# A change to a kernel

A Trainium2 kernel in raw Bass. Each change is traced through the code before it is run; then its result is given, and at the end why.

## The inputs

From the reference program:

~~~python
kernel_name = 'mk_gnn_ffn_d4_gnn_r64_41c606'
~~~

The reference program's inputs, by name, type and shape:

~~~text
x: float32 [128, 512]
src: int32 [2048]
dst: int32 [2048]
edge_weight: float32 [2048]
L0_gnn_emb_1: float32 [512, 128]
L0_gnn_emb_2: float32 [512, 128]
L0_gnn_alpha_p: float32 [1]
L0_gnn_beta_p: float32 [1]
L0_ffn_Wg: float32 [512, 8]
L0_ffn_W1: float32 [8, 512, 1024]
L0_ffn_b1: float32 [8, 1024]
L0_ffn_W2: float32 [8, 1024, 512]
L0_ffn_b2: float32 [8, 512]
L1_gnn_eps: float32 []
L1_gnn_W1: float32 [512, 512]
L1_gnn_b1: float32 [512]
L1_gnn_W2: float32 [512, 512]
L1_gnn_b2: float32 [512]
L1_gnn_gamma: float32 [512]
L1_gnn_beta: float32 [512]
L1_ffn_Wr: float32 [512, 8]
L1_ffn_br: float32 [8]
L1_ffn_W1: float32 [8, 512, 32]
L1_ffn_b1: float32 [8, 32]
L1_ffn_W2: float32 [8, 32, 512]
L1_ffn_b2: float32 [8, 512]
L2_gnn_gate_W: float32 [512, 4]
L2_gnn_gate_b: float32 [4]
L2_gnn_Wl: float32 [4, 2, 512, 512]
L2_gnn_bl: float32 [4, 2, 512]
L2_gnn_Wr: float32 [4, 2, 512, 512]
L2_ffn_rw: float32 [7, 512]
L2_ffn_rb: float32 [7]
L2_ffn_w1: float32 [8, 512, 2048]
L2_ffn_b1: float32 [8, 2048]
L2_ffn_w2: float32 [8, 2048, 512]
L2_ffn_b2: float32 [8, 512]
L3_gnn_Wq: float32 [512, 512]
L3_gnn_Wk: float32 [512, 512]
L3_gnn_Wv: float32 [512, 512]
L3_gnn_Wo: float32 [512, 512]
L3_gnn_ln1_g: float32 [512]
L3_gnn_ln1_b: float32 [512]
L3_gnn_ln2_g: float32 [512]
L3_gnn_ln2_b: float32 [512]
L3_gnn_W1: float32 [512, 32]
L3_gnn_b1: float32 [32]
L3_gnn_W2: float32 [32, 512]
L3_gnn_b2: float32 [512]
L3_ffn_gate_w: float32 [8, 512]
L3_ffn_w1: float32 [8, 1024, 512]
L3_ffn_w2: float32 [8, 512, 1024]
L3_ffn_sg_gate: float32 [1024, 512]
L3_ffn_sg_up: float32 [1024, 512]
L3_ffn_sg_down: float32 [512, 1024]
~~~

## The kernel

This version passes the check below. Parts that the changes do not touch are left out, as marked.

~~~python
from contextlib import ExitStack
import concourse.bass as bass
from concourse import mybir
P = 128
D = 512
KC = D // P
NE = 2048
EC = NE // P
RAW_SLOTS = 8
SPLIT_SLOTS = 4
HOTS = 5
SIM_AT = 10
AHEAD = 2
E8 = 8
E4 = 4
HEADS = 8
DK = D // HEADS
# ... lines 18 to 25 left out
AX_X = mybir.AxisListType.X
G_L0F = 0
G_L1G = G_L0F + 32
G_L2G = G_L1G + 2
G_L2F = G_L2G + 16
G_L3G = G_L2F + 64
G_L3F = G_L3G + 4
# ... lines 33 to 52 left out
BL_COL = 2048
# ... lines 54 to 60 left out
def rounded(g):
    if blocked(g):
        return BLOCKED.index(g), 4
    return g - sum(b < g for b in BLOCKED), 4 if g >= G_L3F else 8
def arrived(g):
# ... lines 66 to 78 stand in the diff
}
def nth(stage, tag):
    return STAGES[stage].index(tag) + 1
def at(count, per, it):
    return count if it is None else count + per * it
def gnn_ffn_kernel(nc, A, out):
    with ExitStack() as ctx:
# ... lines 86 to 90 left out
        def sm(name):
            if name not in named:
                named[name] = ctx.enter_context(nc.semaphore("s_" + name))
            return named[name]
# ... lines 95 to 97 left out
        X = sb("X", [P, D])
        XN = sb("XN", [P, D])
        XT = sb("XT", [P, KC, P])
        x_hi = sb("x_hi", [P, KC, P], F32R)
        x_lo = sb("x_lo", [P, KC, P], F32R)
        h = sb("h", [P, 2, D])
        hT_hi = sb("hT_hi", [P, 2, KC, P], F32R)
# ... lines 105 to 108 left out
        scratch = sb("scratch", [P, 4 * D])
        affine = sb("affine", [P, 4, D])
        side = sb("side", [P, KC, 256])
# ... lines 112 to 119 left out
        c_ds = sb("c_ds", [P, P])
# ... lines 121 to 130 left out
        wg2 = sb("wg2", [P, KC, E4])
# ... lines 132 to 141 left out
        row = sb("row", [P, 8, E8])
        st = sb("st", [P, 6])
        mv = sb("mv", [P, 2])
        rstd = sb("rstd", [P, 2])
        mhalf = sb("mhalf", [P, 1])
        half = sb("half", [16, 2])
# ... lines 148 to 153 stand in the diff
        y = [bank("y0"), bank("y1")]
        wt = [bank("wt0"), bank("wt1")]
        ms = bank("ms")
        landed = [sm(f"landed{i}") for i in range(RAW_SLOTS)]
        w_hi_ready = sm("w_hi_ready")
# ... lines 159 to 186 left out
        def _(sp):
            sp.dma_start(X[:], A["x"]).then_inc(sm("x_in"), 16)
# ... lines 189 to 191 left out
            def small(dst, src, sem):
                sp.dma_start(dst, src).then_inc(sm(sem), 16)
            def early_loads(g):
# ... lines 195 to 205 left out
                if g == RAW_SLOTS:
                    small(wr1[:], A["L1_ffn_Wr"].rearrange("(c p) n -> p c n", p=P), "routers_in")
                    small(wg2[:], A["L2_gnn_gate_W"].rearrange("(c p) n -> p c n", p=P), "routers_in")
                    small(rbias[:, 0, :], A["L1_ffn_br"].partition_broadcast(P), "rbias_in")
                    small(rbias[:, 1, 0:E4], A["L2_gnn_gate_b"].partition_broadcast(P), "rbias_in")
                    small(rbias[:, 2, 0:7], A["L2_ffn_rb"].partition_broadcast(P), "rbias_in")
                    for i, name in enumerate(("L1_gnn_b1", "L1_gnn_b2")):
                        small(brow[32 * i:32 * i + 1, :], A[name].rearrange("(a n) -> a n", a=1), "brow_in")
# ... lines 214 to 219 stand in the diff
                if it is None and g <= RAW_SLOTS:
                    early_loads(g)
                if g >= RAW_SLOTS or it is not None:
                    sp.wait_ge(w_lo_ready, at(4 * (g - RAW_SLOTS + 1), 32, it))
                if blocked(g):
                    for q in range(4):
                        dst = raw[32 * q:32 * q + 32, g % RAW_SLOTS].rearrange("j c n -> j (c n)")
                        sp.dma_start(dst.rearrange("j (b m) -> j b m", m=P), source[q]).then_inc(
# ... lines 228 to 273 left out
            sp.dma_start(out, X[:]).then_inc(sm("out_written"), 16)
            sp.wait_ge(sm("out_written"), 16)
        @block.gpsimd
        def _(pool):
            n = [0]
            def link(ins):
                n[0] += 1
                ins.then_inc(sm("pool_link"), 1)
                pool.wait_ge(sm("pool_link"), n[0])
# ... lines 283 to 288 left out
            def inv_std(tag):
                pool.wait_ge(sm("var"), nth("var", tag))
                link(pool.tensor_scalar(rstd[:, 0:1], mv[:, 1:2], LN_EPS, None, ALU.add))
                pool.tensor_tensor(rstd[:, 1:2], rstd[:, 0:1], mhalf[:], ALU.pow).then_inc(sm("rstd"), 1)
# ... lines 293 to 311 left out
        def _(act):
            def small(dst, src, sem):
                act.dma_start(dst, src).then_inc(sm(sem), 16)
# ... lines 315 to 324 left out
            def round_chunk(g, it=None, also=None):
                if g >= CHUNKS or blocked(g):
                    return
                if g >= SPLIT_SLOTS or it is not None:
                    act.wait_ge(chunk_done, at(g - SPLIT_SLOTS + 1, 8, it))
                if turned(g):
                    for q in range(4):
                        act.wait_ge(w_turned, at(4 * TURNED.index(g) + q + 1, 16, it))
                        act.activation(w_hi[:, g % SPLIT_SLOTS, q], wt[q % 2][:], ACT.Copy).then_inc(w_hi_ready, 1)
                        if also is not None:
                            round_block(also, q, it)
                else:
                    act.wait_ge(landed[g % RAW_SLOTS], at(arrived(g), 16, it))
                    act.activation(w_hi[:, g % SPLIT_SLOTS], raw[:, g % RAW_SLOTS], ACT.Copy).then_inc(w_hi_ready, 4)
            def round_x(tag, plain):
                act.wait_ge(sm("xt"), nth("xt", tag))
                act.activation(x_hi[:], tp[:].rearrange("p (c n) -> p c n", n=P), ACT.Copy).then_inc(sm("xhi"), 1)
                if plain:
                    act.wait_ge(sm("xlo"), nth("xlo", tag))
                    act.activation(XT[:], tp[:].rearrange("p (c n) -> p c n", n=P), ACT.Copy).then_inc(
                        sm("xt32"), 1)
            def round_turned(ready, bank_ap, dst, done):
                act.wait_ge(sm(ready), 1)
                act.activation(dst, bank_ap[:].rearrange("p (c n) -> p c n", n=P), ACT.Copy).then_inc(sm(done), 1)
            def pipeline(pipe, after0):
                def select(q, it=None):
                    e = q // (pipe.U // 2)
                    src = sel_all[:, e] if it is None else sel_all[:].rearrange("p e n -> p (e n)")[
                        :, bass.ds((e + (4 // pipe.U) * it) * P, P)]
                    act.activation(sel[:, q % 2], src.bitcast(F32), ACT.Copy).then_inc(sel_ready, 1)
                def step(s, it=None):
# ... lines 356 to 363 left out
                    else:
# ... lines 365 to 369 left out
                        if s < pipe.n:
                            act.wait_ge(chunk_done, at(pipe.chunk(s) + 1, 8, it))
                            act.activation(h[:, s % 2], pre[s % 2][:], pipe.act).then_inc(h_ready, 1)
# ... lines 373 to 378 left out
                def high_turned(s, it=None):
                    act.wait_ge(h_turned, at(pipe.turned + s, 4, it))
                    act.activation(hT_hi[:, (s - 1) % 2], tp[:].rearrange("p (c n) -> p c n", n=P),
                                   ACT.Copy).then_inc(hT_hi_ready, 1)
                def lead_step(s, g, also):
# ... lines 384 to 388 left out
                    act.activation(h[:, s % 2], pre[s % 2][:], pipe.act).then_inc(sm("gate_ready"), 1)
# ... lines 390 to 402 left out
            def exp_logits(tag, E):
                act.wait_ge(sm("max"), nth("max", tag))
                act.activation(row[:, 1, 0:E], row[:, 0, 0:E], ACT.Exp, bias=row[:, 7, 0:1],
                               accum_out=row[:, 7, 1:2]).then_inc(sm("exp"), 1)
            def halve_bias(cols, raw_cols):
                act.activation(bias_hl[:, cols], scratch[0:16, raw_cols], ACT.Copy).then_inc(sm("bias_hi"), 1)
                act.activation(scratch[0:16, raw_cols], scratch[0:16, raw_cols], ACT.Copy,
                               scale=half[:, 0:1]).then_inc(sm("bias_hi"), 1)
            act.wait_ge(sm("xt"), nth("xt", "l0g"))
            act.activation(XT[:], tp[:].rearrange("p (c n) -> p c n", n=P), ACT.Copy).then_inc(sm("xt32"), 1)
            act.wait_ge(sm("scal_in"), 48)
            act.activation(ab[:], scal[:, 0:2], ACT.Exp).then_inc(sm("ab"), 1)
            act.wait_ge(sm("sel_raw"), 1)
            act.activation(sel_all[:].rearrange("p e n -> p (e n)"), sel_raw, ACT.Copy).then_inc(sm("sel_all"), 1)
            act.wait_ge(sm("sel_all"), 1)
            act.wait_ge(sm("l0g_x12"), 1)
            act.activation(h[:, 0, 0:2 * P], pre[0][:, 0:2 * P], ACT.Copy).then_inc(sm("l0g_x12s"), 1)
            act.wait_ge(sm("max"), nth("max", "l0g"))
            act.activation(mat_b[:], mat_a[:], ACT.Exp, bias=row[:, 0, 0:1],
                           accum_out=row[:, 0, 1:2]).then_inc(sm("exp"), 1)
# ... lines 423 to 427 left out
            act.wait_ge(sm("bias_in"), 64)
            halve_bias(slice(0, 2 * D), slice(0, 2 * D))
            halve_bias(slice(BL_COL, BL_COL + D), slice(2 * D, 3 * D))
            round_x("l0f", True)
            pipeline(L0F, lambda: exp_logits("l0f", E8))
            act.wait_ge(sm("l0_bias"), 1)
            for top in (0, E8):
                small(scratch[top:top + E8, :], A["L2_ffn_b1"], "bias_in")
            small(b2[0:E8, :], A["L1_ffn_b2"], "b2_l1")
# ... lines 437 to 451 stand in the diff
            act.wait_ge(small_done, 1)
            small(b2[0:E8, :], A["L2_ffn_b2"], "b2_l2")
            for i, name in enumerate(("L3_gnn_ln1_g", "L3_gnn_ln1_b", "L3_gnn_ln2_g", "L3_gnn_ln2_b")):
# ... lines 455 to 461 stand in the diff
                    round_chunk(g + AHEAD)
# ... lines 463 to 468 stand in the diff
                    round_chunk(g + 1 + AHEAD)
                    act.wait_ge(sm("gates"), nth("gates", "l2g"))
# ... lines 471 to 477 stand in the diff
                    act.wait_ge(sm("l2g_turned"), s)
                    act.activation(hT_hi[:, 0], tp[:].rearrange("p (c n) -> p c n", n=P), ACT.Copy).then_inc(
                        sm("l2g_hi"), 1)
                    act.activation(aggT_hi[:, 1], wt[0][:].rearrange("p (c n) -> p c n", n=P), ACT.Copy).then_inc(
# ... lines 482 to 485 left out
            round_x("l2f", True)
            pipeline(L2F, leaf_sigmoid)
            small(b2[0:32, :], A["L3_gnn_W2"], "l3_small_in")
            small(b2[32:33, :], A["L3_gnn_b2"].rearrange("(a n) -> a n", a=1), "l3_small_in")
            round_x("l3g", False)
# ... lines 491 to 503 stand in the diff
            for q in range(4):
                round_block(G_L3F, q)
            act.wait_ge(sm("l3g_midT"), 1)
            act.activation(XT[:], tp[:].rearrange("p (c n) -> p c n", n=P), ACT.Copy).then_inc(sm("l3g_midTs"), 1)
            act.wait_ge(sm("l3g_f1"), 1)
            act.activation(fT[0:32, :], ms[0:32, 0:P], ACT.Relu, bias=l3b1[:, 0:1]).then_inc(sm("l3g_f1s"), 1)
# ... lines 510 to 514 left out
        def _(pe):
            def turn_weights(g, q, it=None):
# ... lines 517 to 523 left out
                for c in range(KC):
                    last = pe.transpose(wt[q % 2][:, c * P:(c + 1) * P], raw[:, g % RAW_SLOTS, c, q * P:(q + 1) * P],
                                        ident[:])
                last.then_inc(w_turned, 1)
            def product(g, dst, xs_hi, xs_lo, start, stop, it=None, bias=None, low=None):
                hi, lo = w_hi[:, g % SPLIT_SLOTS], w_lo[:, g % SPLIT_SLOTS]
                passes = [(xs_hi, hi, k) for k in range(KC)] + [(xs_hi, lo, k) for k in range(KC)] + [
                    (xs_lo, hi, k) for k in range(KC)]
                wait_rounded(pe, g, 4, it)
                for i, (xs, ws, k) in enumerate(passes):
                    if i % 3 == 0 and turned(g + AHEAD):
                        turn_weights(g + AHEAD, i // 3, it)
                    if i == KC:
                        pe.wait_ge(w_lo_ready, at(4 * (g + 1), 32, it))
                    if i == 2 * KC and low is not None:
                        pe.wait_ge(low[0], low[1])
                    last = pe.matmul(dst, xs[:, k], ws[:, k], start=start and i == 0,
                                     stop=stop and i == len(passes) - 1 and bias is None)
# ... lines 542 to 548 stand in the diff
            def turn(dst, src, done, n=KC):
                for c in range(n):
                    last = pe.transpose(dst[:, c * P:(c + 1) * P], src[:, c * P:(c + 1) * P], ident[:])
                last.then_inc(done, 1)
            def blocked_columns(ap, c):
                return ap.rearrange("p (n c) -> p c n", c=KC)[:, c]
            def turn_x(tag):
                pe.wait_ge(sm("xn"), nth("xn", tag))
                if tag == "l3f":
                    for c in range(KC):
                        last = pe.transpose(tp[:, c * P:(c + 1) * P], blocked_columns(XN[:], c), ident[:])
                    last.then_inc(sm("xt"), 1)
                else:
                    turn(tp, XN, sm("xt"))
            def logits(tag, w, E):
                pe.wait_ge(sm("xt32"), nth("xt32", tag))
                for c in range(KC):
                    last = pe.matmul(ms[:, 0:E], XT[:, c], w[:, c, 0:E], start=c == 0, stop=c == KC - 1)
                last.then_inc(sm("logits"), 1)
            def turn_gates(tag, n):
                pe.wait_ge(sm("gates"), nth("gates", tag))
                pe.transpose(ms[0:n, 0:P], gates[:, 0:n], ident[:]).then_inc(sm("gT"), 1)
            def seed(tag, dst):
                pe.wait_ge(sm("gTs"), nth("gTs", tag))
                return pe.matmul(dst, gT[:], b2[0:E8, :], start=True, stop=tag != "l1f")
            def pipeline(pipe, router, seeded, between=None):
                def step(s, it=None):
                    g = pipe.chunk(s)
                    low = None
                    if s == 0:
                        pe.wait_ge(sm("xhi"), nth("xhi", pipe.tag))
# ... lines 580 to 621 left out
            pe.wait_ge(sm("xt32"), nth("xt32", "l0g"))
            pe.wait_ge(sm("emb_in"), 32)
            for i in range(2):
                for c in range(KC):
                    last = pe.matmul(pre[0][:, i * P:(i + 1) * P], side[:, c, i * P:(i + 1) * P], XT[:, c],
                                     start=c == 0, stop=c == KC - 1)
            last.then_inc(sm("l0g_x12"), 1)
# ... lines 629 to 640 left out
            for i in range(5):
                for b_ in range(2):
# ... lines 643 to 645 left out
                    pe.matmul(pre[b_][:, 0:256], mat_b[:], XT[:].rearrange("p c n -> p (c n)")[:, cols] if i
                              else XN[:, cols], start=True, stop=True).then_inc(sm("l0g_sweep"), 1)
            def graph_matrices(s):
                if s == 0:
# ... lines 650 to 652 left out
                    for c in range(KC):
                        for i, cols in enumerate((rw_n[:, c * P:(c + 1) * P], blocked_columns(rw_n[:], c))):
                            o = P + (i * KC + c) * 15
                            last = pe.transpose(wt[1][:, o:o + 15], cols, ident[0:15, 0:15])
                    last.then_inc(sm("c_dsT"), 1)
# ... lines 658 to 667 left out
            pe.wait_ge(sm("c_ds"), 1)
            pe.wait_ge(sm("xn"), nth("xn", "l1g"))
            for c in range(KC):
                last = pe.matmul(tp[:, c * P:(c + 1) * P], XN[:, c * P:(c + 1) * P], agg1[:], start=True, stop=True)
            last.then_inc(sm("xt"), 1)
            pe.wait_ge(sm("xhi"), nth("xhi", "l1g"))
# ... lines 674 to 676 left out
            pe.wait_ge(sm("l1g_hThi"), 1)
# ... lines 678 to 683 left out
            for c in range(KC):
                last = pe.matmul(pre[0][:, 0:256], XT[:, c], side[:, c], start=False, stop=c == KC - 1)
            last.then_inc(sm("l1f_pre"), 1)
            turn_gates("l1f", E8)
            pe.wait_ge(sm("b2_l1"), 16)
            seed("l1f", y[0][:])
            pe.wait_ge(sm("l1f_h"), 1)
            turn(tp, h[:, 0], sm("l1f_hT"), 2)
# ... lines 692 to 705 stand in the diff
                if s < E4:
                    pe.matmul(pre[s % 2][:], sel_all[:, 2 * s], bias_hl[:, BL_COL:BL_COL + D], start=True, stop=False)
                    product(g, pre[s % 2][:], x_hi, x_lo, False, False, low=(sm("xlo"), nth("xlo", "l2g")))
# ... lines 709 to 714 stand in the diff
                    if s >= 4:
                        pe.wait_ge(sm("l2g_out"), s - 3)
                    pe.matmul(y[s % 2][:], sel_all[:, 2 * (s - 2) + 1], bias_hl[:, BL_COL:BL_COL + D], start=True,
                              stop=False)
                    product(g, y[s % 2][:], hT_hi[:, 0], hT_lo[:, 0], False, False)
                    product(g + 1, y[s % 2][:], aggT_hi[:, 1], aggT_lo[:, 1], False, True)
                    g += 2
                if 1 <= s <= E4:
                    pe.wait_ge(sm("l2g_h"), s)
                    hs = h[:, (s - 1) % 2]
                    for c in range(KC):
                        pe.transpose(tp[:, c * P:(c + 1) * P], hs[:, c * P:(c + 1) * P], ident[:])
                    for c in range(KC):
                        last = pe.matmul(wt[0][:, c * P:(c + 1) * P], hs[:, c * P:(c + 1) * P], agg2[:], start=True,
                                         stop=True)
                    last.then_inc(sm("l2g_turned"), 1)
            turn_x("l2f")
            pe.wait_ge(sm("b2_l2"), 16)
            pipeline(L2F, lambda: logits("l2f", rwT[:, 0], 7), True)
            turn_x("l3g")
            pe.wait_ge(sm("xhi"), nth("xhi", "l3g"))
            product(G_L3G, pre[0][:], x_hi, x_lo, True, True, low=(sm("xlo"), nth("xlo", "l3g")))
            product(G_L3G + 1, pre[1][:], x_hi, x_lo, True, True)
            pe.wait_ge(sm("l3g_q"), 1)
# ... lines 739 to 745 stand in the diff
                for p in range(2):
                    rows = slice(p * DK, (p + 1) * DK)
# ... lines 748 to 764 stand in the diff
                                     XT[:].rearrange("p c n -> p (c n)")[:, hd * DK:(hd + 1) * DK], start=True, stop=True)
            last.then_inc(sm("l3g_av"), 1)
            pe.wait_ge(sm("l3g_a"), 1)
            turn(tp, h[:, 0], sm("l3g_aT"))
            pe.wait_ge(sm("l3g_aThi"), 1)
            product(G_L3G + 3, pre[1][:], hT_hi[:, 0], hT_lo[:, 0], True, True, low=(sm("l3g_aTlo"), 1))
            pe.wait_ge(sm("l3g_mid"), 1)
# ... lines 772 to 774 left out
            for c in range(KC):
                last = pe.matmul(ms[0:32, 0:P], l3w1[:, c], XT[:, c], start=c == 0, stop=c == KC - 1)
            last.then_inc(sm("l3g_f1"), 1)
# ... lines 778 to 782 left out
        def _(dve):
            n = [0]
            def link(ins):
                n[0] += 1
                ins.then_inc(dve_link, 1)
                dve.wait_ge(dve_link, n[0])
            def chunks4(ap):
                return ap[:].rearrange("p (c n) -> p c n", n=P)
# ... lines 791 to 802 stand in the diff
                    sm("xlo"), 1)
            def low_turned(ready, bank_ap, hi, dst, done):
                dve.wait_ge(sm(ready), 1)
                dve.tensor_tensor(dst, chunks4(bank_ap), hi.bitcast(F32), ALU.subtract).then_inc(sm(done), 1)
            def split_quarter(g, q):
                wait_rounded(dve, g)
                dve.tensor_tensor(w_lo[:, g, q], raw[:, g, q], w_hi[:, g, q].bitcast(F32),
                                  ALU.subtract).then_inc(w_lo_ready, 1)
# ... lines 811 to 822 left out
            def split_chunk(g, it=None, also=None):
                if g >= CHUNKS:
                    return
                i = g % SPLIT_SLOTS
                if turned(g):
                    for q in range(4):
                        if also is not None:
                            transpose_block(also, q, it)
                        wait_rounded(dve, g, q + 1, it)
                        dve.tensor_tensor(w_lo[:, i, q], wt[q % 2][:], w_hi[:, i, q].bitcast(F32),
                                          ALU.subtract).then_inc(w_lo_ready, 1)
                else:
                    wait_rounded(dve, g, 4, it)
                    dve.tensor_tensor(w_lo[:, i], w_blocks if blocked(g) else raw[:, g % RAW_SLOTS],
                                      w_hi[:, i].bitcast(F32), ALU.subtract).then_inc(w_lo_ready, 4)
# ... lines 838 to 848 left out
            def logits_in(tag, E, bias=None):
                dve.wait_ge(sm("logits"), nth("logits", tag))
                if bias is None:
                    link(dve.tensor_copy(row[:, 0, 0:E], ms[:, 0:E]))
                else:
                    return dve.tensor_tensor(row[:, 0, 0:E], ms[:, 0:E], rbias[:, bias, 0:E], ALU.add)
            def negative_max(tag, E):
                link(dve.reduce_max(row[:, 7, 2:3], row[:, 0, 0:E], AX_X))
                dve.tensor_scalar(row[:, 7, 0:1], row[:, 7, 2:3], -1.0, None, ALU.mult).then_inc(sm("max"), 1)
            def softmax_top(tag, E, k):
                dve.wait_ge(sm("exp"), nth("exp", tag))
                link(dve.reciprocal(row[:, 7, 3:4], row[:, 7, 1:2]))
                link(dve.tensor_scalar(row[:, 2, 0:E], row[:, 1, 0:E], row[:, 7, 3:4], None, ALU.mult))
                top(row[:, 2, 0:E], E, k, row[:, 2, 0:E], gates[:, 0:E]).then_inc(sm("gates"), 1)
            def copy_gates(tag):
                dve.wait_ge(sm("gT"), nth("gT", tag))
                dve.tensor_copy(gT[:], ms[0:E8, 0:P]).then_inc(sm("gTs"), 1)
            def pipeline(pipe, router, per_gate, seeded, between=None):
# ... lines 867 to 901 left out
                def add_pair(q, it=None):
                    last = pipe.chunk(2 * q + 3) + (1 if 2 * q + 3 < pipe.n else 0)
# ... lines 904 to 923 left out
            for k in range(EC):
# ... lines 925 to 932 left out
                if k == SIM_AT:
# ... lines 934 to 937 left out
                    dve.tensor_scalar(row[:, 0, 0:1], row[:, 0, 2:3], -1.0, None, ALU.mult).then_inc(sm("max"), 1)
            dve.wait_ge(sm("exp"), nth("exp", "l0g"))
# ... lines 940 to 950 left out
            dve.scalar_tensor_tensor(out=mat_a[:], in0=mat_a[:], scalar=row[:, 1, 0:1], in1=mat_b[:],
                                     op0=ALU.mult, op1=ALU.add).then_inc(sm("l0g_a"), 1)
# ... lines 953 to 955 left out
            for i in range(5):
                for b_ in range(2):
                    cols = slice(b_ * 256, b_ * 256 + 256)
                    dve.wait_ge(sm("l0g_sweep"), 2 * i + b_ + 1)
                    dst = X[:, cols] if i == 4 else XT[:].rearrange("p c n -> p (c n)")[:, cols]
                    dve.tensor_tensor(dst, pre[b_][:, 0:256], h[:, int(i < 4), cols], ALU.add).then_inc(
# ... lines 962 to 971 left out
            def halve_bias(cols, raw_cols):
                hl = bias_hl[:, cols]
                return dve.scalar_tensor_tensor(out=hl, in0=hl.bitcast(F32), scalar=half[:, 1:2],
                                                in1=scratch[0:16, raw_cols], op0=ALU.mult, op1=ALU.add)
            def graph_matrices(s):
                if s == 0:
# ... lines 978 to 985 left out
                    dve.tensor_scalar(mat_a[:], c_ds[:], row[:, 3, 2:3], None, ALU.mult).then_inc(sm("agg2_rows"), 1)
                if s == 2:
# ... lines 988 to 991 left out
                    dve.scalar_tensor_tensor(out=agg1[:], in0=ident[:], scalar=row[:, 3, 3:4], in1=c_ds[:],
                                             op0=ALU.mult, op1=ALU.add).then_inc(sm("c_ds"), 1)
# ... lines 994 to 997 left out
            dve.wait_ge(sm("bias_hi"), 4)
            link(halve_bias(slice(0, 2 * D), slice(0, 2 * D)))
            halve_bias(slice(BL_COL, BL_COL + D), slice(2 * D, 3 * D)).then_inc(sm("l0_bias"), 1)
            def route_l0():
                logits_in("l0f", E8)
                negative_max("l0f", E8)
                softmax_top("l0f", E8, 2)
# ... lines 1005 to 1024 stand in the diff
            dve.wait_ge(sm("gates"), nth("gates", "l1f"))
            dve.wait_ge(sm("l1f_pre"), 1)
            dve.scalar_tensor_tensor(out=h[:, 0, 0:256].rearrange("p (e n) -> p e n", n=H1),
                                     in0=pre[0][:, 0:256].rearrange("p (e n) -> p e n", n=H1), scalar=0.0,
# ... lines 1029 to 1048 stand in the diff
                    split_chunk(g + 1 + AHEAD)
# ... lines 1050 to 1056 stand in the diff
                    dve.wait_ge(sm("l2g_hi"), 2 * s)
                    dve.tensor_tensor(hT_lo[:, 0], chunks4(tp), hT_hi[:, 0].bitcast(F32), ALU.subtract).then_inc(
                        sm("l2g_lo"), 1)
                    dve.tensor_tensor(aggT_lo[:, 1], chunks4(wt[0]), aggT_hi[:, 1].bitcast(F32),
                                      ALU.subtract).then_inc(sm("l2g_lo"), 1)
            dve.wait_ge(sm("l2g_summed"), E4)
            layer_norm("l2f")
            low_x("l2f")
            def route_tree():
                logits_in("l2f", 7, 2).then_inc(sm("l2f_tree"), 1)
# ... lines 1067 to 1071 left out
                for n_, (a, b) in ((2, (3, 4)), (4, (4, None))):
# ... lines 1073 to 1075 left out
                    last = dve.tensor_tensor(nxt[:, :, 1], leaf, p[:, n_ - 1:2 * n_ - 1], ALU.mult)
                    if b is None:
                        last.then_inc(sm("gates"), 1)
                    else:
                        link(last)
            pipeline(L2F, route_tree, 2, True)
            layer_norm("l3g")
            low_x("l3g")
# ... lines 1084 to 1107 stand in the diff
            dve.tensor_tensor(h[:, 0].rearrange("t (j p d) -> t p j d", p=2, d=DK),
# ... lines 1109 to 1135 stand in the diff
                negative_max("l3f", E8)
                dve.wait_ge(sm("exp"), nth("exp", "l3f"))
                link(top(row[:, 0, 0:E8], E8, 2, row[:, 1, 0:E8], row[:, 2, 0:E8]))
                link(dve.reduce_sum(row[:, 7, 3:4], row[:, 2, 0:E8], AX_X))
                link(dve.reciprocal(row[:, 7, 4:5], row[:, 7, 3:4]))
# ... lines 1141 to 1165 left out
~~~

## The check

Each version is built for the chip and then run in the instruction-level simulator with its race detector on. The run must end, and the outputs must be finite and agree with the reference within bounds. A version can fail by a data race, a semaphore race, a deadlock, NaN or inf, wrong values, a read of memory that it has not written, or a refusal by the build. The simulator fills memory that was never written with NaN and refuses most reads of bytes that still belong to an earlier tile. The race detector takes semaphore waits and drains, with what follows from them, as order. Queue order serves between TensorE's matmuls and transposes, except in the row-tile case below; on another engine it does not order a compute instruction's write after an earlier compute instruction's read, whatever the distance. It also counts as data races, when nothing orders them, two engines on one PSUM bank and 32-partition quadrant, reads included; two matmuls from different row tiles of one tiling mode into one bank and quadrant; and two Pool instructions in which different Q7 cores both read or both write the same 16 partitions, the cores being counted from each operand's start partition. A wait on an engine's compute instruction covers its earlier compute instructions. Most reads of SBUF or PSUM bytes last written under another tensor's name are refused, padding included.

## Change 1, to the kernel above

~~~diff
--- before.py
+++ after.py
@@ -66,13 +66,14 @@
     return sum(64 if blocked(c) else 16 for c in range(g % RAW_SLOTS, g + 1, RAW_SLOTS))
 NORMED = ["l0g", "l0f", "l1g", "l1g_out", "l1f", "l2g", "l2f", "l3g", "l3g_mid", "l3g_out", "l3f"]
 LAYERS = [t for t in NORMED if "_" not in t]
+PRODUCTS = [t for t in LAYERS if t not in ("l0g", "l1f")]
 STAGES = {
     "var": NORMED, "rstd": NORMED,
     "xn": LAYERS, "xt": LAYERS,
-    "xhi": LAYERS[1:], "xlo": LAYERS[1:],
+    "xhi": PRODUCTS, "xlo": PRODUCTS,
     "xt32": [t for t in LAYERS if t not in ("l1g", "l3g")],
     "logits": ["l0f", "l1f", "l2g", "l2f", "l3f"],
-    "max": ["l0g", "l0f", "l2g", "l3f"], "exp": ["l0g", "l0f", "l2g", "l3g", "l3f"],
+    "max": ["l0g", "l0f", "l2g", "l3f"], "exp": ["l0g", "l0f", "l2g", "l3f"],
     "gates": ["l0f", "l1f", "l2g", "l2f"],
     "gT": ["l0f", "l1f", "l2f"], "gTs": ["l0f", "l1f", "l2f"],
     "seed": ["l0f", "l2f"],
@@ -148,6 +149,7 @@
         hot = raw[:, RAW_SLOTS - 1].rearrange("p c n -> p (c n)")
         sel_raw = h[0:16, :, :].rearrange("p b n -> p (b n)")
         cmp = mat_b[:].rearrange("p (a n) -> p a n", a=2)
+        weighted = side[:].rearrange("p c n -> p (c n)")
         w_blocks = scratch[:].rearrange("p (c n) -> p c n", c=KC)
         pre = [bank("pre0"), bank("pre1")]
         tp = bank("tp")
@@ -214,6 +216,7 @@
                     small(brow[64:65, 0:E8 * H1], A["L1_ffn_b1"].rearrange("(a e) n -> a (e n)", a=1), "brow_in")
                     small(affine[:, 0], A["L1_gnn_gamma"].partition_broadcast(P), "affine_l1")
                     small(affine[:, 1], A["L1_gnn_beta"].partition_broadcast(P), "affine_l1")
+                    small(affine[:, 2:4], A["L1_ffn_W2"].rearrange("(c a) b n -> (a b) c n", a=4), "l1f_w2")
                     small(l3w1[:], A["L3_gnn_W1"].rearrange("(c p) n -> p c n", p=P), "l3_small_in")
                     small(l3b1[:], A["L3_gnn_b1"].rearrange("(n a) -> n a", a=1), "l3_small_in")
             def load(g, source, it=None):
@@ -437,15 +440,11 @@
             round_x("l1g", False)
             act.wait_ge(chunk_done, G_L1G + 1)
             act.activation(h[:, 0], pre[0][:], ACT.Relu).then_inc(sm("l1g_h"), 1)
+            round_turned("l1g_hT", tp, hT_hi[:, 0], "l1g_hThi")
             round_chunk(G_L1G + 2)
-            round_turned("l1g_hT", tp, hT_hi[:, 0], "l1g_hThi")
-            act.wait_ge(sm("bias_in"), 96)
-            halve_bias(slice(0, BL_COL), slice(0, BL_COL))
             round_chunk(G_L1G + 3)
-            act.wait_ge(sm("l2_bias"), 1)
-            small(scratch[:, 0:2 * D].rearrange("p (c n) -> p c n", n=D),
-                  A["L1_ffn_W2"].rearrange("(c a) b n -> (a b) c n", a=4), "l1f_w2")
-            round_x("l1f", True)
+            act.wait_ge(sm("xt"), nth("xt", "l1f"))
+            act.activation(XT[:], tp[:].rearrange("p (c n) -> p c n", n=P), ACT.Copy).then_inc(sm("xt32"), 1)
             act.wait_ge(sm("l1f_hT"), 1)
             act.activation(h[:, 1, 0:2 * P], tp[:, 0:2 * P], ACT.Copy).then_inc(sm("l1f_hTs"), 1)
             small_done = sm("l1f_done")
@@ -455,7 +454,6 @@
                 small(affine[:, i], A[name].partition_broadcast(P), "affine_l3")
             round_x("l2g", True)
             round_turned("l2g_xagg", y[0], aggT_hi[:, 0], "l2g_xagghi")
-            exp_logits("l2g", E4)
             g = G_L2G
             for s in range(E4 + 2):
                 if s < E4:
@@ -463,6 +461,11 @@
                     round_chunk(g + 1 + AHEAD)
                     act.wait_ge(chunk_done, g + 2)
                     act.activation(h[:, s % 2], pre[s % 2][:], ACT.Relu).then_inc(sm("l2g_h"), 1)
+                    if s == 0:
+                        exp_logits("l2g", E4)
+                    if s == 0:
+                        act.wait_ge(sm("bias_in"), 96)
+                    halve_bias(slice(s * D, s * D + D), slice(s * D, s * D + D))
                     g += 2
                 if s >= 2:
                     round_chunk(g + AHEAD)
@@ -471,7 +474,7 @@
                     act.wait_ge(chunk_done, g + 2)
                     if s >= 4:
                         act.wait_ge(sm("l2g_summed"), s - 3)
-                    act.activation(scratch[:, (s % 2) * D:(s % 2 + 1) * D], y[s % 2][:], ACT.Relu,
+                    act.activation(weighted[:, (s % 2) * D:(s % 2 + 1) * D], y[s % 2][:], ACT.Relu,
                                    scale=gates[:, s - 2:s - 1]).then_inc(sm("l2g_out"), 1)
                     g += 2
                 if 1 <= s <= E4:
@@ -491,13 +494,15 @@
             round_chunk(G_L3G + 2)
             act.wait_ge(chunk_done, G_L3G + 1)
             act.activation(h[:, 0], pre[0][:], ACT.Copy).then_inc(sm("l3g_q"), 1)
-            round_chunk(G_L3G + 3)
             act.wait_ge(sm("l3g_qT"), 1)
             act.activation(scratch[:, 2 * D:3 * D], tp[:], ACT.Copy).then_inc(sm("l3g_qTs"), 1)
+            round_chunk(G_L3G + 3)
+            for p in range(2):
+                act.wait_ge(sm("l3g_centred"), p + 1)
+                act.activation(scratch[:, p * D:p * D + D], scratch[:, p * D:p * D + D], ACT.Exp).then_inc(
+                    sm("l3g_exp"), 1)
             act.wait_ge(chunk_done, G_L3G + 3)
             act.activation(XT[:].rearrange("p c n -> p (c n)"), y[0][:], ACT.Copy).then_inc(sm("l3g_v"), 1)
-            act.wait_ge(sm("l3g_centred"), 1)
-            act.activation(scratch[:, 0:2 * D], scratch[:, 0:2 * D], ACT.Exp).then_inc(sm("exp"), 1)
             act.wait_ge(sm("l3g_pT"), 1)
             act.activation(side[:, 0:2].rearrange("p c n -> p (c n)"), tp[:], ACT.Copy).then_inc(sm("l3g_pTs0"), 1)
             round_turned("l3g_aT", tp, hT_hi[:, 0], "l3g_aThi")
@@ -542,7 +547,7 @@
                 if bias is not None:
                     pair, rows, halves = bias
                     if g in (G_L0F, G_L2F):
-                        pe.wait_ge(sm("l0_bias" if g == G_L0F else "l2_bias"), 1)
+                        pe.wait_ge(*((sm("l0_bias"), 1) if g == G_L0F else (sm("l2_bias"), 4)))
                     pe.wait_ge(sel_ready, pair)
                     last = pe.matmul(dst, rows, halves, start=False, stop=True)
                 last.then_inc(chunk_done, 1)
@@ -692,14 +697,13 @@
             pe.wait_ge(sm("l1f_hTs"), 1)
             pe.wait_ge(sm("l1f_w2"), 16)
             for c in range(2):
-                last = pe.matmul(y[0][:], h[:, 1, c * P:(c + 1) * P], scratch[:, c * D:(c + 1) * D], start=False,
+                last = pe.matmul(y[0][:], h[:, 1, c * P:(c + 1) * P], affine[:, 2 + c], start=False,
                                  stop=c == 1)
             last.then_inc(sm("l1f_y"), 1)
             turn_x("l2g")
             for c in range(KC):
                 last = pe.matmul(y[0][:, c * P:(c + 1) * P], XN[:, c * P:(c + 1) * P], agg2[:], start=True, stop=True)
             last.then_inc(sm("l2g_xagg"), 1)
-            logits("l2g", wg2, E4)
             g = G_L2G
             pe.wait_ge(sm("xhi"), nth("xhi", "l2g"))
             for s in range(E4 + 2):
@@ -709,6 +713,8 @@
                     if s == 0:
                         pe.wait_ge(sm("l2g_xagghi"), 1)
                     product(g + 1, pre[s % 2][:], aggT_hi[:, 0], aggT_lo[:, 0], False, True, low=(sm("l2g_xagglo"), 1))
+                    if s == 0:
+                        logits("l2g", wg2, E4)
                     g += 2
                 if s >= 2:
                     pe.wait_ge(sm("l2g_lo"), 2 * (s - 1))
@@ -739,7 +745,6 @@
             turn(tp, h[:, 0], sm("l3g_qT"))
             pe.wait_ge(sm("l3g_k"), 1)
             turn(y[1], h[:, 1], sm("l3g_kT"))
-            product(G_L3G + 2, y[0][:], x_hi, x_lo, True, True)
             pe.wait_ge(sm("l3g_qTs"), 1)
             pe.wait_ge(sm("l3g_kTs"), 1)
             for j in range(HEADS // 2):
@@ -748,17 +753,17 @@
                     last = pe.matmul(pre[p][:, j * P:(j + 1) * P], scratch[rows, 2 * D + j * P:2 * D + (j + 1) * P],
                                      scratch[rows, 3 * D + j * P:3 * D + (j + 1) * P], start=True, stop=True)
             last.then_inc(sm("l3g_scores"), 1)
-            pe.wait_ge(sm("l3g_p"), 1)
+            product(G_L3G + 2, y[0][:], x_hi, x_lo, True, True)
             for p in range(2):
+                pe.wait_ge(sm("l3g_p"), p + 1)
                 for j in range(HEADS // 2):
                     i = 4 * p + j
                     last = pe.transpose((tp, y[1])[p][:, j * P:(j + 1) * P], scratch[:, i * P:(i + 1) * P], ident[:])
-            last.then_inc(sm("l3g_pT"), 1)
+                last.then_inc(sm("l3g_pT"), 1)
             pe.wait_ge(sm("l3g_v"), 1)
-            pe.wait_ge(sm("l3g_pTs0"), 1)
-            pe.wait_ge(sm("l3g_pTs1"), 1)
             probs_T = side[:].rearrange("p c n -> p (c n)")
             for p in range(2):
+                pe.wait_ge(sm("l3g_pTs0" if p == 0 else "l3g_pTs1"), 1)
                 for j in range(HEADS // 2):
                     i, hd = 4 * p + j, 2 * j + p
                     last = pe.matmul(pre[0][:, hd * DK:(hd + 1) * DK], probs_T[:, i * P:(i + 1) * P],
@@ -791,12 +796,17 @@
             def statistics(tag, src):
                 link(dve.bn_stats(st[:], src))
                 dve.bn_aggr(mv[:], st[:]).then_inc(sm("var"), 1)
-            def normalise(tag, dst, src):
-                dve.wait_ge(sm("rstd"), nth("rstd", tag))
-                return dve.tensor_scalar(dst, src, mv[:, 0:1], rstd[:, 1:2], ALU.subtract, ALU.mult)
+            def centre_scale(tag, dst, src, gamma):
+                dve.wait_ge(sm("var"), nth("var", tag))
+                return dve.scalar_tensor_tensor(out=dst, in0=src, scalar=mv[:, 0:1], in1=gamma, op0=ALU.subtract,
+                                                op1=ALU.mult)
+            def times_rstd_plus(dst, src, add):
+                return dve.scalar_tensor_tensor(out=dst, in0=src, scalar=rstd[:, 1:2], in1=add, op0=ALU.mult,
+                                                op1=ALU.add)
             def layer_norm(tag):
                 statistics(tag, X[:])
-                normalise(tag, XN[:], X[:]).then_inc(sm("xn"), 1)
+                dve.wait_ge(sm("rstd"), nth("rstd", tag))
+                dve.tensor_scalar(XN[:], X[:], mv[:, 0:1], rstd[:, 1:2], ALU.subtract, ALU.mult).then_inc(sm("xn"), 1)
             def low_x(tag):
                 dve.wait_ge(sm("xhi"), nth("xhi", tag))
                 dve.tensor_tensor(x_lo[:], chunks4(tp), x_hi[:].bitcast(F32), ALU.subtract).then_inc(
@@ -1005,20 +1015,16 @@
             pipeline(L0F, route_l0, 1, True, graph_matrices)
             layer_norm("l1g")
             low_x("l1g")
-            split_chunk(G_L1G + 2)
             low_turned("l1g_hThi", tp, hT_hi[:, 0], hT_lo[:, 0], "l1g_hTlo")
             dve.wait_ge(sm("affine_l1"), 32)
             link(dve.tensor_tensor(X[:], X[:], affine[:, 1], ALU.add))
-            dve.wait_ge(sm("bias_hi"), 6)
-            halve_bias(slice(0, BL_COL), slice(0, BL_COL)).then_inc(sm("l2_bias"), 1)
-            split_chunk(G_L1G + 3)
             dve.wait_ge(chunk_done, G_L1G + 2)
             statistics("l1g_out", pre[1][:])
-            link(normalise("l1g_out", XN[:], pre[1][:]))
-            link(dve.tensor_tensor(XN[:], XN[:], affine[:, 0], ALU.mult))
-            link(dve.tensor_tensor(X[:], X[:], XN[:], ALU.add))
+            link(centre_scale("l1g_out", XN[:], pre[1][:], affine[:, 0]))
+            dve.wait_ge(sm("rstd"), nth("rstd", "l1g_out"))
+            link(times_rstd_plus(X[:], XN[:], X[:]))
             layer_norm("l1f")
-            low_x("l1f")
+            split_chunk(G_L1G + 2)
             dve.wait_ge(sm("rbias_in"), 48)
             link(logits_in("l1f", E8, 0))
             top(row[:, 0, 0:E8], E8, 1, row[:, 5, 0:E8], gates[:, 0:E8]).then_inc(sm("gates"), 1)
@@ -1029,20 +1035,24 @@
                                      in1=gates[:, 0:E8].unsqueeze(2).broadcast_to([P, E8, H1]), op0=ALU.max,
                                      op1=ALU.mult).then_inc(sm("l1f_h"), 1)
             copy_gates("l1f")
+            split_chunk(G_L1G + 3)
             dve.wait_ge(sm("l1f_y"), 1)
             dve.tensor_tensor(X[:], X[:], y[0][:], ALU.add).then_inc(sm("l1f_done"), 1)
             dve.wait_ge(sm("l1f_done"), 1)
             layer_norm("l2g")
             low_x("l2g")
             low_turned("l2g_xagghi", y[0], aggT_hi[:, 0], aggT_lo[:, 0], "l2g_xagglo")
-            link(logits_in("l2g", E4, 1))
-            negative_max("l2g", E4)
-            softmax_top("l2g", E4, 2)
             g = G_L2G
             for s in range(E4 + 2):
                 if s < E4:
                     split_chunk(g + AHEAD)
                     split_chunk(g + 1 + AHEAD)
+                    if s == 0:
+                        link(logits_in("l2g", E4, 1))
+                        negative_max("l2g", E4)
+                        softmax_top("l2g", E4, 2)
+                    dve.wait_ge(sm("bias_hi"), 4 + 2 * (s + 1))
+                    halve_bias(slice(s * D, s * D + D), slice(s * D, s * D + D)).then_inc(sm("l2_bias"), 1)
                     g += 2
                 if s >= 2:
                     split_chunk(g + AHEAD)
@@ -1050,7 +1060,7 @@
                     dve.wait_ge(sm("l2g_out"), s - 1)
                     if s >= 3:
                         dve.wait_ge(sm("l2g_summed"), s - 2)
-                    dve.tensor_tensor(X[:], X[:], scratch[:, (s % 2) * D:(s % 2 + 1) * D], ALU.add).then_inc(
+                    dve.tensor_tensor(X[:], X[:], weighted[:, (s % 2) * D:(s % 2 + 1) * D], ALU.add).then_inc(
                         sm("l2g_summed"), 1)
                     g += 2
                 if 1 <= s <= E4:
@@ -1084,24 +1094,26 @@
             split_chunk(G_L3G + 2)
             dve.wait_ge(chunk_done, G_L3G + 2)
             dve.tensor_copy(h[:, 1], pre[1][:]).then_inc(sm("l3g_k"), 1)
-            split_chunk(G_L3G + 3)
             dve.wait_ge(sm("l3g_kT"), 1)
             dve.tensor_copy(scratch[:, 3 * D:4 * D], y[1][:]).then_inc(sm("l3g_kTs"), 1)
             dve.wait_ge(sm("l3g_scores"), 1)
             S = scratch[:, 0:2 * D].rearrange("p (i n) -> p i n", n=P)
             for p in range(2):
-                link(dve.scalar_tensor_tensor(out=S[:, 4 * p:4 * p + 4], in0=chunks4(pre[p]), scalar=DK ** -0.5,
+                hs = slice(4 * p, 4 * p + 4)
+                link(dve.scalar_tensor_tensor(out=S[:, hs], in0=chunks4(pre[p]), scalar=DK ** -0.5,
                                               in1=pen[:].unsqueeze(1).broadcast_to([P, 4, P]), op0=ALU.mult,
                                               op1=ALU.add))
-            link(dve.reduce_max(row[:, 0, :], S, AX_X))
-            dve.tensor_tensor(S, S, row[:, 0, :].unsqueeze(2).broadcast_to([P, HEADS, P]), ALU.subtract).then_inc(
-                sm("l3g_centred"), 1)
-            dve.wait_ge(sm("exp"), nth("exp", "l3g"))
-            dve.tensor_tensor(S, S, c_ds[:].unsqueeze(1).broadcast_to([P, HEADS, P]), ALU.mult).then_inc(sm("l3g_p"), 1)
-            dve.wait_ge(sm("l3g_p"), 1)
+                link(dve.reduce_max(row[:, 0, hs], S[:, hs], AX_X))
+                dve.tensor_tensor(S[:, hs], S[:, hs], row[:, 0, hs].unsqueeze(2).broadcast_to([P, 4, P]),
+                                  ALU.subtract).then_inc(sm("l3g_centred"), 1)
+            for p in range(2):
+                hs = slice(4 * p, 4 * p + 4)
+                dve.wait_ge(sm("l3g_exp"), p + 1)
+                dve.tensor_tensor(S[:, hs], S[:, hs], c_ds[:].unsqueeze(1).broadcast_to([P, 4, P]), ALU.mult).then_inc(
+                    sm("l3g_p"), 1)
+            dve.wait_ge(sm("l3g_pT"), 2)
+            dve.tensor_copy(side[:, 2:4].rearrange("p c n -> p (c n)"), y[1][:]).then_inc(sm("l3g_pTs1"), 1)
             link(dve.reduce_sum(row[:, 1, :], S, AX_X))
-            dve.wait_ge(sm("l3g_pT"), 1)
-            dve.tensor_copy(side[:, 2:4].rearrange("p c n -> p (c n)"), y[1][:]).then_inc(sm("l3g_pTs1"), 1)
             link(dve.tensor_scalar(row[:, 2, :], row[:, 1, :], 1e-30, None, ALU.max))
             link(dve.reciprocal(row[:, 3, :], row[:, 2, :]))
             dve.wait_ge(sm("l3g_av"), 1)
@@ -1109,27 +1121,28 @@
                               pre[0][:].rearrange("t (j p d) -> t p j d", p=2, d=DK),
                               row[:, 3, :].rearrange("t (p j) -> t p j", p=2).unsqueeze(3).broadcast_to(
                                   [P, 2, 4, DK]), ALU.mult).then_inc(sm("l3g_a"), 1)
+            split_chunk(G_L3G + 3)
             low_turned("l3g_aThi", tp, hT_hi[:, 0], hT_lo[:, 0], "l3g_aTlo")
             transpose_blocks(G_L3F)
             split_chunk(G_L3F)
             dve.wait_ge(chunk_done, G_L3G + 4)
             link(dve.tensor_tensor(h[:, 1], XN[:], pre[1][:], ALU.add))
             statistics("l3g_mid", h[:, 1])
-            link(normalise("l3g_mid", h[:, 1], h[:, 1]))
             dve.wait_ge(sm("affine_l3"), 64)
-            link(dve.tensor_tensor(h[:, 1], h[:, 1], affine[:, 0], ALU.mult))
-            dve.tensor_tensor(h[:, 1], h[:, 1], affine[:, 1], ALU.add).then_inc(sm("l3g_mid"), 1)
+            link(centre_scale("l3g_mid", h[:, 1], h[:, 1], affine[:, 0]))
+            dve.wait_ge(sm("rstd"), nth("rstd", "l3g_mid"))
+            times_rstd_plus(h[:, 1], h[:, 1], affine[:, 1]).then_inc(sm("l3g_mid"), 1)
             link(dve.tensor_tensor(X[:], X[:], affine[:, 3], ALU.add))
             transpose_blocks(G_L3F + 1)
-            split_chunk(G_L3F + 1)
             dve.wait_ge(sm("l3g_mid"), 1)
             dve.wait_ge(sm("l3g_f2"), 1)
             link(dve.tensor_tensor(h[:, 1], h[:, 1], y[0][:], ALU.add))
             statistics("l3g_out", h[:, 1])
-            link(normalise("l3g_out", h[:, 1], h[:, 1]))
-            link(dve.tensor_tensor(h[:, 1], h[:, 1], affine[:, 2], ALU.mult))
-            link(dve.tensor_tensor(X[:], X[:], h[:, 1], ALU.add))
+            link(centre_scale("l3g_out", h[:, 1], h[:, 1], affine[:, 2]))
+            dve.wait_ge(sm("rstd"), nth("rstd", "l3g_out"))
+            link(times_rstd_plus(X[:], h[:, 1], X[:]))
             layer_norm("l3f")
+            split_chunk(G_L3F + 1)
             low_x("l3f")
             def route_l3():
                 logits_in("l3f", E8)
~~~

### Trace

1. Hunks in order.
- Tables: `PRODUCTS` leaves l0g and l1f out of xhi/xlo; exp loses l3g.
- `weighted` names `side` as [P, 1024].
- SP loads L1_ffn_W2 into `affine[:, 2:4]`, semaphore l1f_w2.
- ACT l1: `round_turned` before chunk 34, bias halving and W2 load removed, l1f only fills XT.
- ACT l2g: `exp_logits` and quarter-wise `halve_bias` inside the loop; outputs go to `weighted`.
- ACT l3g: chunk 117 rounded later, exp in halves on l3g_exp.
- PE: l2_bias at 4, W2 from affine, l2g logits after chunk 35, l3g product 116 after the scores, l3g_pT raised twice.
- DVE: helpers `centre_scale` and `times_rstd_plus`, splits moved, l2g router and bias in the loop, l3g by halves, split 119 after layer_norm l3f.

2. Counts. The bases are L0F 0, L1G 32, L2G 34, L2F 50, L3G 114, L3F 118. xhi is now l0f 1, l1g 2, l2g 3, l2f 4, l3g 5, l3f 6. The producers match: l1f no longer calls `round_x` or `low_x`. xt32 keeps l1f at 3, and ACT still raises it there. exp has l0g, l0f, l2g, l3f, and the l3g activations now raise `l3g_exp`. The counts agree.

3. `small(affine[:, 2:4], ...)`: dst is [128, 2, 512]. The source has a=4, b=32 (E8*H1=256), c=2, so (a b)=128 by 2 by 512. PE waits `l1f_w2` at 16 and reads `affine[:, 2 + c]`, fp32 in SBUF like its lhsT. Could the L3 load overwrite it early? ACT waits `small_done` = l1f_done, which DVE raises after l1f_y, itself after both matmuls. DVE's affine 0/1 reads are linked before it as well. No printed l0g line uses affine; hidden l0g lines cannot be judged.

4. Layer 1 progress. DVE now waits `chunk_done` 34 before `split_chunk(34)`. That count means chunks 0..33 are done, so chunk 34's split is needed only if product(32) turned it. Products 32 and 33 would turn 34 and 35 if those were in TURNED. The list is hidden, yet the L2G loop uses wt[0] for the aggregates with no turning handshake in the printed code, and the printed turned counts step by `16` per iteration as in a loop. This leaves a small unseen dependence. ACT `round_chunk(34)` needs 31 and `round_chunk(35)` needs 32, both already reached. `low_turned("l1g_hThi")` follows ACT's round_turned with no blocker.

5. l1f tp. ACT copies tp to XT and raises xt32. The next tp writer is `turn(tp, h[:, 0], sm("l1f_hT"), 2)`, after l1f_h, which follows l1f_pre, whose matmuls read that XT. The removed low reader had needed its own order; none is needed now.

6. New norm arithmetic. `centre_scale` gives (x-mean)*gamma; `times_rstd_plus` multiplies by rstd and adds X, already X+beta. Same value. It waits var before reading mv, since bn_aggr is not linked, and Pool meanwhile only reads mv. A rewrite of mv follows an rstd wait, hence Pool's read, and DVE's read is linked. The pre[1] operand is the only PSUM input. For l3g_mid, affine 0 and 1 play gamma and beta after affine_l3 at 64; the unlinked last write is met by `dve.wait_ge(sm("l3g_mid"), 1)`, which also precedes the next var. l3g_out uses affine 2, with affine 3 already in X.

7. Does the l2g router cycle? At s=0 g=34: ACT rounds 36 (needs 33) and 37 (needs 34), then waits chunk_done 36. DVE splits 36 and 37, then waits logits. PE runs 34 and 35 with splits done earlier and l2g_xagglo raised before the loop, then logits. DVE raises max; ACT, past h, does Exp; DVE finishes gates. ACT halves bias, DVE waits bias_hi 6. At s=1 chunk 38 needs 35. Gates are wanted by ACT first at s=2. No cycle exists.

8. Late readers at s=0. XT is still the l2g copy, and ACT's next XT write is in l2f. ms was last read by the l1f gT copy, and PE passed gTs in `seed`. tp is overwritten first at s=1; by then PE has waited xlo (DVE's read) and xt32 in logits (ACT's read). gates was read by turn_gates l1f, whose gT DVE waited for. Each old use is closed.

9. Bias quarters. The earlier two calls raise bias_hi to 4; s=0..3 wait for 6, 8, 10, 12, matching two increments each. Columns s*D..s*D+D cover 0..2048, disjoint from BL_COL, which PE reads concurrently. DMA data is met by bias_in 96. Does anything overwrite scratch first? The W2 load left it and l2g outputs moved to side, so no. l2_bias reaches 4, and PE waits exactly 4 before the first bias matmul of chunk 50.

10. `weighted`: slots 0..511 and 512..1023 of side. PE's W1 read ended before l1f_pre, long before s=2. ACT at s=4 rewrites slot 0 after l2g_summed 1; s=5 slot 1 after 2. DVE reads after l2g_out s-1. The l3g writes of side come much later, on ACT and DVE, after DVE's sums. No printed DMA refills side in between; hidden loads stay unseen.

11. l3g halves. Half p: DVE writes S[:, 4p:4p+4], links, takes the max, subtracts, raises l3g_centred p+1. ACT exponentiates exactly columns p*512..p*512+511 and raises l3g_exp. While ACT is on half 0, DVE touches S 4:8 and row 0 columns 4:8 only. DVE multiplies after l3g_exp p+1; PE transposes after l3g_p p+1. `reduce_sum` lost its l3g_p wait, but l3g_pT at 2 follows PE's wait for l3g_p 2, so both products have landed.

12. Banks there. Product 116 into y[0] runs while DVE reads pre[0]/pre[1]: different banks. tp was released by l3g_qTs, y[1] by l3g_kTs. After l3g_pT 1 ACT reads tp while PE writes y[1]; DVE reads y[1] only at 2. The AV matmuls write pre[0] after DVE's score reads, via l3g_p. For p=0 they read side columns 0..511 after l3g_pTs0, for p=1 512..1023 after l3g_pTs1.

13. Could v stall? ACT waits centred 1 and 2, then chunk_done 117. PE issues 116 after the scores with 116 rounded and split already; it needs nothing from the exp. Chunk 117 needs 114 to round; DVE splits it after l3g_a, and PE needs it only after l3g_aThi. DVE's following low_turned waits on ACT, which waits on PE's turn, needing only l3g_a. This runs on.

14. scratch is not overwritten between transpose_blocks and it, and the f2 wait depends on ACT's f1s, printed before the hidden ACT tail. PE needs 119 only in the L3F pipeline. The next transpose into scratch now has fewer links after the split's read; the transpose body, with its waits, is left out, so this stays a small risk.

15. Weighing: no printed line yields a fault. The riskiest new access is reduce_sum's read of S half 1, closed by `dve.wait_ge(sm("l3g_pT"), 2)`. The remaining doubts are hidden users of side and affine, and scratch reuse after split 119. The forecast is that the version passes.

Verdict before the run: it passes the check (chance of passing: 82 in 100).

### Result

The version passed the check.

## Why change 1 passed

A near version failed with a data race:

~~~text
RaceCondition: Single-core race (core 0)
READ(mv) without proper synchronization with prior op WRITE(mv) which is DVE instruction #189, but this READ is only synchronized with DVE instructions through #188.
Prior Instruction I-3814 : DVE BNStatsAggregate wait:S[s_dve_link]>=37 out=[dt.float32@mv_set:[[2, 128], [1, 2]]] in=[dt.float32@st_set:[[6, 128], [1, 6]]]  update:S[s_var]++1
[cut]
~~~

From that version to this one (the hunks that bear on the fault; 7 others are left out):

~~~diff
--- before.py
+++ after.py
@@ -796,5 +797,6 @@
                 link(dve.bn_stats(st[:], src))
                 dve.bn_aggr(mv[:], st[:]).then_inc(sm("var"), 1)
-            def centre_scale(dst, src, gamma):
+            def centre_scale(tag, dst, src, gamma):
+                dve.wait_ge(sm("var"), nth("var", tag))
                 return dve.scalar_tensor_tensor(out=dst, in0=src, scalar=mv[:, 0:1], in1=gamma, op0=ALU.subtract,
                                                 op1=ALU.mult)
@@ -1019,5 +1021,5 @@
             dve.wait_ge(chunk_done, G_L1G + 2)
             statistics("l1g_out", pre[1][:])
-            link(centre_scale(XN[:], pre[1][:], affine[:, 0]))
+            link(centre_scale("l1g_out", XN[:], pre[1][:], affine[:, 0]))
             dve.wait_ge(sm("rstd"), nth("rstd", "l1g_out"))
             link(times_rstd_plus(X[:], XN[:], X[:]))
@@ -1125,18 +1130,18 @@
             statistics("l3g_mid", h[:, 1])
             dve.wait_ge(sm("affine_l3"), 64)
-            link(centre_scale(h[:, 1], h[:, 1], affine[:, 0]))
+            link(centre_scale("l3g_mid", h[:, 1], h[:, 1], affine[:, 0]))
             dve.wait_ge(sm("rstd"), nth("rstd", "l3g_mid"))
             times_rstd_plus(h[:, 1], h[:, 1], affine[:, 1]).then_inc(sm("l3g_mid"), 1)
             link(dve.tensor_tensor(X[:], X[:], affine[:, 3], ALU.add))
             transpose_blocks(G_L3F + 1)
-            split_chunk(G_L3F + 1)
             dve.wait_ge(sm("l3g_mid"), 1)
             dve.wait_ge(sm("l3g_f2"), 1)
             link(dve.tensor_tensor(h[:, 1], h[:, 1], y[0][:], ALU.add))
             statistics("l3g_out", h[:, 1])
-            link(centre_scale(h[:, 1], h[:, 1], affine[:, 2]))
+            link(centre_scale("l3g_out", h[:, 1], h[:, 1], affine[:, 2]))
             dve.wait_ge(sm("rstd"), nth("rstd", "l3g_out"))
             link(times_rstd_plus(X[:], h[:, 1], X[:]))
             layer_norm("l3f")
+            split_chunk(G_L3F + 1)
             low_x("l3f")
             def route_l3():
~~~

The easiest place to break is the reordered norm. The old `normalise` waited for `rstd` before reading `mv`. Pool's `inv_std` waits for `var` before raising `rstd`, so that one wait also covered `bn_aggr`.

The change reads `mv[:, 0:1]` in `centre_scale` before any `rstd` wait, and `bn_aggr` raises only `var` and is not linked. The added line `dve.wait_ge(sm("var"), nth("var", tag))` orders the read.

The near version's helper lacked that line and took no `tag`. Its message names READ(mv) against instruction #189, I-3814, a BNStatsAggregate that updates `s_var`. The reader was synchronized only through #188, likely the linked `bn_stats`. The message does not name the reader; likely it is the first `centre_scale`, for l1g_out, as the three calls share the fault.

The rule comes from the message and the check's text. The Trainium skill's Vector engine page agrees for the chip: without a semaphore, a [P,1] statistic used by the next op as its scalar operand is read stale. In `layer_norm` the `rstd` wait still precedes the read. The split softmax is ordered by `l3g_centred`, `l3g_exp`, `l3g_p` and `l3g_pT`.

The trace in hindsight. The forecast was right. Step 6 decided it: "It waits var before reading mv, since bn_aggr is not linked", and the lack of that wait is exactly the near version's fault. Recounted: `bias_hi` 6, 8, 10, 12 against four plus two per quarter; `l3g_pT` reaches 2; chunk 117 needs `chunk_done` 114 to round. Step 15 ranked the `reduce_sum` read of S as riskiest, although step 6 had the access that a run shows breaking. Steps 4, 10 and 14 rested partly on left-out lines (the TURNED list, hidden users of `side`, the body of `transpose_blocks`), and step 3 left hidden l0g uses of `affine` open. The pass settles these doubts for the simulator only; on a chip they are not run.

To carry over. When a wait is moved past a read to start work earlier, check whether it also covered, through another engine, an unlinked same-engine producer such as `bn_aggr`. If it did, the early read needs its own order after that producer, such as a wait on that producer's semaphore or an explicit drain.
